# A change to a kernel

A Trainium2 kernel in raw Bass. Each change is traced through the code before it is run; then its result is given, and at the end why.

## The inputs

From the reference program:

~~~python
kernel_name = 'mk_perceiver_d1_seqx_r2_9a9650'
~~~

The reference program's inputs, by name, type and shape:

~~~text
x: float32 [16, 64, 512]
ctx_768: float32 [16, 1601, 384]
L0_xattn_ln1_g: float32 [512]
L0_xattn_ln1_b: float32 [512]
L0_xattn_ln2_g: float32 [384]
L0_xattn_ln2_b: float32 [384]
L0_xattn_Wq: float32 [512, 512]
L0_xattn_bq: float32 [512]
L0_xattn_Wk: float32 [384, 512]
L0_xattn_bk: float32 [512]
L0_xattn_Wv: float32 [384, 512]
L0_xattn_bv: float32 [512]
L0_xattn_Wo: float32 [512, 512]
L0_xattn_bo: float32 [512]
L0_attn_Wq: float32 [512, 512]
L0_attn_bq: float32 [512]
L0_attn_Wk: float32 [512, 512]
L0_attn_bk: float32 [512]
L0_attn_Wv: float32 [512, 512]
L0_attn_bv: float32 [512]
L0_attn_Wo: float32 [512, 512]
L0_attn_bo: float32 [512]
L0_attn_rel_emb: float32 [1023, 32]
L0_ffn_W1: float32 [2048, 512]
L0_ffn_b1: float32 [2048]
L0_ffn_W2: float32 [512, 2048]
L0_ffn_b2: float32 [512]
~~~

## The kernel

This version passes the check below. Parts that the changes do not touch are left out, as marked.

~~~python
from contextlib import ExitStack
import concourse.bass as bass
from concourse import mybir
F32 = mybir.dt.float32
F16 = mybir.dt.float16
BF16 = mybir.dt.bfloat16
ALU = mybir.AluOpType
ACT = mybir.ActivationFunctionType
AX = mybir.AxisListType
P = 128
def build_program(nc, A, out, dump=None):
    B, L, D = A["x"].shape
    _, S, DC = A["ctx_768"].shape
    E = A["L0_xattn_Wq"].shape[1]
    ROWS = B * L
    NT = ROWS // P
    KD, KC, KE = D // P, DC // P, E // P
    FT = S // P
    TAIL = S - FT * P
    NJ = FT + 1
# ... lines 21 to 24 left out
    SCALE = float(E) ** -0.5
    EPS = 1e-5
    ctx = ExitStack()
    with ctx:
        def sb(name, shape, dt=F32, stack=ctx):
            return stack.enter_context(nc.sbuf_tensor(name, shape, dt))
        def sem(name):
            return ctx.enter_context(nc.semaphore(name))
        bank = [ctx.enter_context(nc.psum_tensor(f"bank{i}", [P, 512], F32)) for i in range(2)]
        scores_ps = [ctx.enter_context(nc.psum_tensor(f"scores_ps{i}", [P, 1024], F32)) for i in range(2)]
        u_ps = ctx.enter_context(nc.psum_tensor("u_ps", [P, 512], F32))
        max_ps = ctx.enter_context(nc.psum_tensor("max_ps", [P, 512], F32))
        ones_f = sb("ones_f", [P, P])
        ident_f = sb("ident_f", [P, P])
# ... lines 39 to 41 left out
        x_sb = sb("x_sb", [P, NT, D])
        VEC = {}
        rows = 0
        for key, n in (("xattn_ln1_g", KD), ("xattn_ln1_b", KD), ("xattn_bq", KE), ("xattn_bk", KE),
                       ("xattn_ln2_g", KC), ("xattn_ln2_b", KC), ("xattn_bv", KE), ("attn_bq", KD),
                       ("attn_bk", KD), ("ffn_b1", A["L0_ffn_b1"].shape[0] // P)):
            VEC[key] = (rows, n)
            rows += n
        NVEC = rows
        vec_rows = sb("vec_rows", [NVEC, P])
        vec = sb("vec", [P, NVEC])
        vec_s = sb("vec_s", [P, NVEC])
        def cols(key, c):
            return vec_s[:, VEC[key][0] + c:VEC[key][0] + c + 1]
        def col(key, c):
            return vec[:, VEC[key][0] + c:VEC[key][0] + c + 1]
# ... lines 58 to 66 stand in the diff
        AREA = 172 * 1024
        area = sb("area", [P, AREA // 4])
        def carve(at, shape, dt=F32):
            size = 1
            for n in shape[1:]:
                size *= n
            size *= mybir.dt.size(dt)
            assert at % 4 == 0 and at + size <= AREA, (at, size)
            v = area[0:shape[0], at // 4:(at + size + 3) // 4]
            v = v if dt == F32 else v.bitcast(dt)
            if len(shape) > 2:
                letters = "abcde"[:len(shape) - 1]
                v = v.rearrange(f"p ({' '.join(letters)}) -> p {' '.join(letters)}", **{l: n for l, n in zip(letters[1:], shape[2:])})
            return v, at + (size + 3) // 4 * 4
        at = 0
# ... lines 82 to 89 stand in the diff
        DENSE_SMALL = at
        a_f, at = carve(at, [P, KC + 1, 512])
        ln_st = sb("ln_st", [P, NT, 6])
        ln_mv = sb("ln_mv", [P, NT, 2])
        ln_ve = sb("ln_ve", [P, NT])
        ln_r = sb("ln_r", [P, NT])
# ... lines 96 to 100 left out
        NPART = 3
        a_all, at = carve(at, [P, B, NPART * KC + 1, L], BF16)
        raw = pair([P, NJ, DC])
# ... lines 104 to 115 stand in the diff
        ve = pair([P, NJ])
# ... lines 117 to 123 stand in the diff
        mxa, at = carve(at, [P, L])
        mxb, at = carve(at, [P, L])
        mx, at = carve(at, [P, P])
        mq, at = carve(at, [L, 1])
        mbc, at = carve(at, [P, L])
        rz, at = carve(at, [P, L])
        F = A["L0_ffn_b1"].shape[0]
        KF = F // P
        H = D // A["L0_attn_rel_emb"].shape[1]
        DH = D // H
        HC = P // DH
        HP = H // 2
        REL = 2 * L
        MAXP = (A["L0_attn_rel_emb"].shape[0] + 1) // 2
        at = 0
        awq, at = carve(at, [P, KD, D])
        awk, at = carve(at, [P, KD, D])
        awv, at = carve(at, [P, KD, D])
        awo, at = carve(at, [P, KD, D])
        assert at <= DENSE_KEPT
        at = DENSE_SMALL
        w1T, at = carve(at, [P, KD, F], F16)
        w2T, at = carve(at, [P, KF, D], F16)
        rel_rows, at = carve(at, [REL, HC, DH])
        relbd, at = carve(at, [P, HC, REL])
        xbo, at = carve(at, [P, D])
        abo, at = carve(at, [P, D])
        fb2, at = carve(at, [P, D])
        abv, at = carve(at, [P, HP * DH])
        small, at = carve(at, [P, 64])
        BUF = at
        wraw, at = carve(at, [P, 4 * F])
        wneg, at = carve(at, [P, 4 * F], F16)
        wter, at = carve(at, [P, 4 * F], F16)
        at = BUF
        c2T, at = carve(at, [P, KC, P])
        yn, at = carve(at, [P, D])
        yT, at = carve(at, [P, KD, P])
        q2T, at = carve(at, [P, KD, P])
        kbd, at = carve(at, [P, KD, 2, HC, L])
        vbd, at = carve(at, [P, HP, 2, 2, DH])
        gs, at = carve(at, [P, H, REL])
        rsk, at = carve(at, [P, H, L])
        ssb, at = carve(at, [P, H, L])
        psb, at = carve(at, [P, H, L])
        ptT, at = carve(at, [P, HP, P])
        ctxT, at = carve(at, [P, KD, P])
        zn, at = carve(at, [P, D])
        zh, at = carve(at, [P, KD, P], F16)
        zl, at = carve(at, [P, KD, P], F16)
        gf, at = carve(at, [P, KF, P])
        gh, at = carve(at, [P, KF, P], F16)
        gl, at = carve(at, [P, KF, P], F16)
        xb2, at = carve(at, [P, D])
        ot, at = carve(at, [P, D])
        xc, at = carve(at, [P, D])
        zc, at = carve(at, [P, D])
# ... lines 181 to 184 left out
        ksc = sb("ksc", [P, KD])
        rows16, _ = carve(at, [P, 6, H]); at = _
        skew = nc.dram_tensor("skew", (P, H * REL), F32, kind="Internal").ap()
        anti_f = sb("anti_f", [P, P])
        ws, wr, ww = bank[0], bank[1], max_ps
        gbank = [scores_ps[1][:, 0:512], scores_ps[1][:, 512:1024]]
        names = """consts_ready ident_ready vec_loaded vec_T vec_ready x_loaded wq_loaded wk_loaded
            ln_stat ln_aggr ln_var ln_rstd ln_done xT_ready yT_out prep_ps prep_out uc_ready a_fp32 a_part
            xvo_loaded wo_ps wo_out sel_ready raw_tail_zero bn_done aggr_done var_ready negmu_ready rstd_ready nb_ready xn_done hi_ready lo_ready
            tp_ready evac_done score_done max_a max_b max_tail max_all maxT_ready maxq_ready maxbc_ready maxbc_copied
            sub_done exp_done ph_ready pl_ready pv_done rz_ready c_ready out_stored
            dense_loaded rows_loaded w_loaded zeros_done rel_ps rel_step ab_step sum_ps ternary_step turned_w_ps turned_w
            c2_ready o_ps o_taken yT_ps yT_taken q2_ps q2_taken k2_ps k2_taken v2_ps v2_taken
            g_ps g_taken g_stored r_loaded s_ps s_step clip_done radd_done rowmax_done rowsub_done rowexp_done rowsum_done
            inv_step pn_done pt_ps pt_taken ctx_ps ctx_taken ao_ps ao_taken zT_ps zh_taken zT_taken f_ps gelu_done
            gh_ready gl_ready0 gl_ready1 out_ps out_ready x1_step st1 ag1 va1 rs1 y_ready st2 ag2 va2 rs2 z_ready xb_ready
            xb2_ready stored ab2_step""".split()
        s = {n: sem(n) for n in names}
        raw_loaded = [[sem(f"raw_loaded{u}{g}") for g in range(NG)] for u in range(2)]
        acur_loaded = [sem(f"acur_loaded{u}") for u in range(2)]
# ... lines 205 to 211 stand in the diff
        OUT_S = OUT_WQT + KE
# ... lines 213 to 225 stand in the diff
            return (k, 0) if u == 1 else (k - 1, 1)
        def after(k, u):
            return (k, 1) if u == 0 else (k + 1, 0)
        def turned(u, j):
            return bank[(u + j) % 2][:, 0:KC * P].bitcast(F16).rearrange("p (h c k) -> p h c k", h=2, c=KC)
# ... lines 231 to 234 left out
        def at_least(eng, semaphore, value):
            if not (isinstance(value, int) and value <= 0):
                eng.wait_ge(semaphore, value)
        def wait_alone(eng, semaphore, value):
            eng.wait_ge(s["ident_ready"], 1)
# ... lines 240 to 245 left out
        def run_dense(eng, step):
            step(0, True, False, False)
            step(1, True, True, False)
            step(2, True, True, True)
            with eng.Fori(3, NT) as t:
                step(t, True, True, True)
            step(NT, False, True, True)
            step(NT + 1, False, False, True)
# ... lines 254 to 265 stand in the diff
                js = [j for j in GROUPS[g] if j < FT]
                sp.dma_start(raw[u][:, js[0]:js[-1] + 1, :], full[:, js[0]:js[-1] + 1, :]).then_inc(raw_loaded[u][g], 16)
                if g == NG - 1:
                    tail = ctx_in[n, FT * P:S, :] if isinstance(n, int) else ctx_in[bass.ds(n, 1), FT * P:S, :].squeeze(0)
# ... lines 270 to 275 stand in the diff
            for g in range(NG):
                load_group(1, 1, g)
            def load_a(n, u):
                sp.dma_start(acur[u][:, :, :], a_all[:, n, :, :] if isinstance(n, int) else
                             a_all[:, bass.ds(n, 1), :, :].squeeze(1)).then_inc(acur_loaded[u], 16)
            sp.wait_ge(s["a_part"], NAF)
            load_a(0, 0)
            load_a(1, 1)
            sp.wait_ge(s["a_part"], 2 * NAF)
            with sp.Fori(0, B // 2 - 1) as k:
                for u in range(2):
                    for g in range(NG):
                        wait_alone(sp, s["lo_ready"], NJ * 2 * k + NJ * u + GROUPS[g][-1] + 1)
                        load_group(2 * k + 2 + u, u, g)
                    wait_alone(sp, s["score_done"], NJ * 2 * k + NJ * (u + 1))
                    load_a(2 * k + 2 + u, u)
            sp.wait_ge(s["c_ready"], B)
            for dst, key in ((awq, "attn_Wq"), (awk, "attn_Wk"), (awv, "attn_Wv"), (awo, "attn_Wo")):
                sp.dma_start(dst, A["L0_" + key].rearrange("(c p) e -> p c e", p=P)).then_inc(s["dense_loaded"], 16)
            first_rel = MAXP - 1 - L
            for h in range(HC):
                sp.dma_start(rel_rows[:, h, :], A["L0_attn_rel_emb"][first_rel:first_rel + REL, :]).then_inc(s["rows_loaded"], 16)
            for dst, key in ((xbo, "xattn_bo"), (abo, "attn_bo"), (fb2, "ffn_b2")):
                sp.dma_start(dst, A["L0_" + key].partition_broadcast(P)).then_inc(s["rows_loaded"], 16)
            bv = A["L0_attn_bv"].rearrange("(hp two d) -> two hp d", two=2, d=DH)
            for v in range(2):
                sp.dma_start(abv[v * L:(v + 1) * L, :].rearrange("p (hp d) -> p hp d", d=DH), bv[v].partition_broadcast(L)).then_inc(s["rows_loaded"], 16)
            sp.dma_start(wraw[:, :].rearrange("p (c e) -> p c e", c=KF), A["L0_ffn_W1"].rearrange("(c p) e -> p c e", p=P)).then_inc(s["w_loaded"], 16)
            sp.wait_ge(s["ternary_step"], 5)
            sp.dma_start(wraw[:, :].rearrange("p (c e) -> p c e", c=KD), A["L0_ffn_W2"].rearrange("(c p) e -> p c e", p=P)).then_inc(s["w_loaded"], 16)
            def skew_store(t):
                at_least(sp, s["radd_done"], t)
                sp.wait_ge(s["g_taken"], KD * (t + 1))
                sp.dma_start(skew, gs.rearrange("p h r -> p (h r)")).then_inc(s["g_stored"], 16)
            def skew_load(t):
                sp.wait_ge(s["g_stored"], 16 * (t + 1))
                for v in range(2):
                    src = bass.AP(tensor=skew.tensor, offset=v * L * H * REL + L - 1, ap=[[H * REL - 1, L], [REL, H], [1, L]])
                    sp.dma_start(rsk[v * L:(v + 1) * L, :, :], src).then_inc(s["r_loaded"], 16)
# ... lines 315 to 326 left out
        def _(pool):
# ... lines 328 to 341 left out
            def rstd(k, u, g):
# ... lines 343 to 348 left out
                pool.tensor_tensor(nb[u][:, sl], nb[u][:, sl], rs[u][:, sl], ALU.mult).then_inc(s["nb_ready"], 1)
            def low_part(k, u, j):
# ... lines 351 to 353 left out
                pool.tensor_tensor(xl[u][0:m, j, :], raw[u][0:m, j, :], xh[u][0:m, j, :], ALU.subtract).then_inc(s["lo_ready"], 1)
            def p_low(k, u):
                n = 2 * k + u
                pool.wait_ge(s["ph_ready"], n + 1)
                pool.tensor_tensor(pl[u][:, :, :], pf[u][:, :, :], ph[u][:, :, :], ALU.subtract).then_inc(s["pl_ready"], 1)
            def step(k, u, first=False, last=False):
                for j in range(NJ):
                    low_part(k, u, j)
                    if j == 1:
                        rstd(k, u, 1)
                    if j == 5:
                        rstd(k, u, 2)
                    if j == 9 and not last:
                        rstd(*after(k, u), 0)
                    if j == 10 and not first:
# ... lines 369 to 375 stand in the diff
                step(k, 1)
            step(B // 2 - 1, 0)
            step(B // 2 - 1, 1, last=True)
            p_low(B // 2 - 1, 1)
            def pw(a, b, t, var, done):
                pool.wait_ge(s[var], t + 1)
                pool.tensor_tensor(sm(b), sm(a), minus_half[:, 0:1], ALU.pow).then_inc(s[done], 1)
            pool.affine_select(out=anti_f[:, :], in_=ones_f[:, :], compare_op=ALU.is_equal, fill=0.0, base=-(P - 1),
                               pattern=[[1, P]], channel_multiplier=1).then_inc(s["rel_step"], 1)
            pool.wait_ge(s["c_ready"], B)
            pool.wait_ge(s["rows_loaded"], 16 * (HC + 5))
            pool.tensor_tensor(xbo, xbo, xvo_bias, ALU.add).then_inc(s["xb_ready"], 1)
            pool.wait_ge(s["xb_ready"], 1)
            for t in range(NT):
                pool.tensor_tensor(x_sb[:, t, :], x_sb[:, t, :], xbo, ALU.add).then_inc(s["xb_ready"], 1)
            def dense(t, c1, c2, c3):
                if c1:
                    pw(VE1, RS1, t, "va1", "rs1")
                if c2:
# ... lines 395 to 397 left out
                    pool.tensor_tensor(xb2, zc, fb2, ALU.add).then_inc(s["xb2_ready"], 1)
            run_dense(pool, dense)
        @block.scalar
        def _(act):
            act.wait_ge(s["ident_ready"], 1)
            act.copy(ident_h[:, :], ident_f[:, :]).then_inc(s["ident_ready"], 1)
            act.copy(ones_h[:, :], ones_f[:, :]).then_inc(s["ident_ready"], 1)
# ... lines 405 to 464 stand in the diff
                act.wait_ge(s["nb_ready"], NG * n + GROUP_OF[j] + 1)
                act.activation(raw[u][0:m, j, :], raw[u][0:m, j, :], ACT.Identity, bias=nb[u][0:m, j:j + 1],
                               scale=rs[u][0:m, j:j + 1]).then_inc(s["xn_done"], 1)
            def high_part(k, u, j):
# ... lines 469 to 472 left out
                act.copy(xh[u][0:m, j, :], raw[u][0:m, j, :]).then_inc(s["hi_ready"], 1)
            def exps(k, u):
                n = 2 * k + u
                act.wait_ge(s["sub_done"], n + 1)
                act.activation(pf[u][:, :, :], pf[u][:, :, :], ACT.Exp, bias=0.0, scale=1.0).then_inc(s["exp_done"], 1)
            def p_high(k, u):
# ... lines 479 to 487 stand in the diff
                        exps(*before(k, u))
# ... lines 489 to 496 stand in the diff
            step(B // 2 - 1, 0)
            step(B // 2 - 1, 1)
            exps(B // 2 - 1, 1)
            p_high(B // 2 - 1, 1)
            def gelus(t, half):
                for f4 in range(2 * half, 2 * half + 2):
# ... lines 503 to 505 left out
                    for f in range(4):
                        act.activation(gf[:, 4 * f4 + f, :], FBANK[f4][:, f * P:(f + 1) * P], ACT.Gelu, bias=col("ffn_b1", 4 * f4 + f),
                                       scale=1.0).then_inc(s["gelu_done"], 1)
            def row_exp(t):
                act.wait_ge(s["rowsub_done"], t + 1)
                act.activation(psb, ssb, ACT.Exp, bias=0.0, scale=1.0).then_inc(s["rowexp_done"], 1)
# ... lines 512 to 516 left out
            def yT_out(t):
# ... lines 518 to 520 left out
            def qk_out(t):
# ... lines 522 to 525 left out
                for m in range(KD):
                    for h in range(HC):
                        act.activation(kbd[h * DH:(h + 1) * DH, m, :, h, :],
                                       ww[h * DH:(h + 1) * DH, m * P:(m + 1) * P].rearrange("p (b j) -> p b j", b=2), ACT.Identity,
                                       bias=ksc[h * DH:(h + 1) * DH, m:m + 1], scale=DH ** -0.5).then_inc(s["k2_taken"], 1)
# ... lines 531 to 558 left out
        def _(pe):
            pe.wait_ge(s["ident_ready"], 3)
            pe.wait_ge(s["vec_loaded"], 16 * len(VEC))
            pe.transpose(max_ps[:, 0:NVEC], vec_rows[:, :], ident_f[0:NVEC, 0:NVEC]).then_inc(s["vec_T"], 1)
            pe.wait_ge(s["wk_loaded"], 16)
            for e in range(KE):
                for c in range(KC):
                    ins = pe.transpose(tb[e][:, c * P:(c + 1) * P], wk[:, c, e * P:(e + 1) * P], ident_f[:, :])
                ins.then_inc(s["prep_ps"], 1)
            pe.wait_ge(s["wq_loaded"], 16)
            for e in range(KE):
                pe.wait_ge(s["prep_out"], e + 1)
                for c in range(KD):
                    ins = pe.transpose(tb[e][:, c * P:(c + 1) * P], wq[:, c, e * P:(e + 1) * P], ident_f[:, :])
                ins.then_inc(s["prep_ps"], 1)
            pe.wait_ge(s["vec_ready"], 2)
            for n, (w, vec_key, kk) in enumerate(((wk, "xattn_ln2_b", KC), (wq, "xattn_ln1_b", KD))):
                for e in range(KE):
                    for c in range(kk):
# ... lines 578 to 599 stand in the diff
                    pe.wait_ge(s["ln_done"], NT + t + 1)
                    at_least(pe, s["yT_out"], t - 2)
# ... lines 602 to 644 stand in the diff
                at_least(pe, s["evac_done"], NJ * n + j - 1)
                tp = turned(u, j)
                for h, src in enumerate((xh, xl)):
                    for c in range(KC):
                        ins = pe.transpose(tp[:, h, c, 0:m], src[u][0:m, j, c * P:(c + 1) * P], ident_h[0:m, 0:m])
                ins.then_inc(s["tp_ready"], 1)
            def scores(k, u, j):
                n, m = 2 * k + u, P if j < FT else TAIL
# ... lines 653 to 658 stand in the diff
                    w = min(BANKT, NJ - j)
                    o = scores_ps[u][:, j * L:(j + w) * L].rearrange("p (t q) -> p t q", t=w)
                    pe.matmul(o, sel_b[:, :], acur[u][:, NPART * KC, :].unsqueeze(1).to_broadcast([P, w, L]),
# ... lines 662 to 670 left out
            def turn_max(k, u):
                pe.wait_ge(s["max_all"], 2 * k + u + 1)
                pe.transpose(max_ps[:, 0:P], mx[:, :], ident_f[:, :]).then_inc(s["maxT_ready"], 1)
# ... lines 674 to 677 left out
            def products(k, u, js):
# ... lines 679 to 682 left out
                for j in js:
# ... lines 684 to 689 left out
                    for b in (ph, pl):
                        ins = pe.matmul(u_ps[:, KC * L:(KC + 1) * L], ones_h[0:m, :], b[u][0:m, j, :], start=False,
                                        stop=(j == NJ - 1 and b is pl), skip_group_check=True)
# ... lines 693 to 698 stand in the diff
                    elif done:
                        scores(*before(k, u), NJ - 1)
                    if done:
                        if j == 1:
                            turn_max(*before(k, u))
                        if j == 2:
# ... lines 705 to 710 stand in the diff
                step(k, 0)
                step(k, 1)
            step(B // 2 - 1, 0)
            step(B // 2 - 1, 1)
            scores(B // 2 - 1, 1, NJ - 1)
# ... lines 716 to 719 left out
            pe.wait_ge(s["c_ready"], B)
# ... lines 721 to 724 left out
            pe.transpose(ws[0:1, 256:384], sm(BMAX), ident_f[:, :]).then_inc(s["rel_ps"], 1)
# ... lines 726 to 873 left out
        def _(dve):
# ... lines 875 to 886 left out
            def variances(k, u, g):
# ... lines 888 to 890 left out
                dve.tensor_scalar(nb[u][:, sl], mv[u][:, sl, 0], -1.0, None, ALU.mult).then_inc(s["negmu_ready"], 1)
                dve.tensor_scalar(ve[u][:, sl], mv[u][:, sl, 1], EPS, None, ALU.add).then_inc(s["var_ready"], 1)
# ... lines 893 to 898 left out
            dve.wait_ge(s["vec_T"], 1)
            dve.tensor_copy(vec[:, :], max_ps[:, 0:NVEC]).then_inc(s["vec_ready"], 1)
            dve.tensor_scalar(vec_s[:, :], max_ps[:, 0:NVEC], SCALE, None, ALU.mult).then_inc(s["vec_ready"], 1)
# ... lines 902 to 904 left out
            def row_stats(i, h):
                src = (x_sb, y)[i]
                half = range(NT // 2 * h, NT // 2 * (h + 1))
                for t in half:
                    if i == 0:
                        dve.wait_ge(s["x_loaded"], 16 * (t + 1))
                    else:
                        dve.wait_ge(s["ln_done"], t + 1)
                    dve.bn_stats(ln_st[:, t, :], src[:, t, :]).then_inc(s["ln_stat"], 1)
                for t in half:
                    dve.wait_ge(s["ln_stat"], NT * i + t + 1)
                    dve.bn_aggr(ln_mv[:, t, :], ln_st[:, t, :]).then_inc(s["ln_aggr"], 1)
                dve.wait_ge(s["ln_aggr"], NT * i + half[-1] + 1)
                dve.tensor_scalar(ln_ve[:, half[0]:half[-1] + 1], ln_mv[:, half[0]:half[-1] + 1, 1], EPS, None, ALU.add).then_inc(s["ln_var"], 1)
            def row_norm(i, h):
                src = (x_sb, y)[i]
                dve.wait_ge(s["ln_rstd"], 2 * i + h + 1)
                for t in range(NT // 2 * h, NT // 2 * (h + 1)):
                    dve.tensor_scalar(y[:, t, :], src[:, t, :], ln_mv[:, t, 0:1], ln_r[:, t:t + 1], ALU.subtract,
                                      ALU.mult).then_inc(s["ln_done"], 1)
# ... lines 925 to 929 left out
            row_stats(1, 1)
# ... lines 931 to 955 stand in the diff
                    dve.wait_ge(s["bn_done"], NJ * (2 * ahead[0] + ahead[1]) + ahead[2] + 1)
                dve.wait_ge(s["tp_ready"], NJ * n + j + 1)
                at_least(dve, s["score_done"], NJ * n + j - 1)
# ... lines 959 to 988 left out
            def context(k, u):
# ... lines 990 to 993 left out
                dve.tensor_tensor(cT[:, :, bass.ds(n * L, L)], u_ps[:, 0:KC * L].rearrange("p (c q) -> p c q", q=L),
                                  rz[:, :].unsqueeze(1).to_broadcast([P, KC, L]), ALU.mult).then_inc(s["c_ready"], 1)
            def step(k, u, done=2, last=False):
                for j in range(NJ):
                    ahead = (k, u, NJ - 1) if j == 0 else None if last else (*after(k, u), j - 1)
                    if ahead:
                        stats(*ahead)
                    if done and j == 1:
                        max_rest(*before(k, u))
                    evacuate(k, u, j, ahead)
                    if ahead:
                        gather(*ahead)
                    if done:
                        if j == 1:
                            max_of_query(*before(k, u))
                        if j == 3:
                            copy_max(*before(k, u))
                            subtract_max(*before(k, u))
                    if j == 8 and done == 2:
# ... lines 1013 to 1020 stand in the diff
                step(k, 1)
            step(B // 2 - 1, 0)
            step(B // 2 - 1, 1, last=True)
            K = B // 2 - 1
# ... lines 1025 to 1035 left out
            dve.wait_ge(s["c_ready"], B)
            dve.wait_ge(s["pl_ready"], B)
            dve.tensor_reduce(sm(BMAX), vec[:, VEC["ffn_b1"][0]:VEC["ffn_b1"][0] + KF], AX.X, ALU.max, apply_absolute_value=True).then_inc(s["ab_step"], 1)
# ... lines 1039 to 1052 left out
            for w in range(2):
# ... lines 1054 to 1071 left out
                for o in range(nout):
                    for c8 in range(0, nin, 8 if nin > 4 else 4):
                        n8 = min(8, nin)
                        dve.wait_ge(s["turned_w_ps"], GW * w + i + 1)
                        dst = w1T[:, o, c8 * P:(c8 + n8) * P] if w == 0 else w2T[:, o, :]
# ... lines 1077 to 1081 left out
            def c2(t):
                at_least(dve, s["o_ps"], t)
                src = cT[:, :, t * P:(t + 1) * P] if isinstance(t, int) else cT[:, :, bass.ds(t * P, P)]
# ... lines 1085 to 1199 left out
~~~

## The check

Each version is built for the chip and then run in the instruction-level simulator with its race detector on. The run must end, and the outputs must be finite and agree with the reference within bounds. A version can fail by a data race, a semaphore race, a deadlock, NaN or inf, wrong values, a read of memory that it has not written, or a refusal by the build. The simulator fills memory that was never written with NaN and refuses most reads of bytes that still belong to an earlier tile.

## Change 1, to the kernel above

~~~diff
--- before.py
+++ after.py
@@ -58,9 +58,7 @@
         yT_all = sb("yT_all", [P, KD, ROWS])
         cT = yT_all[:, 0:KC, :]
         sel_b = sb("sel_b", [P, P], BF16)
-        s_vec = sb("s_vec", [P, KE])
         t_vec = sb("t_vec", [P, KE])
-        r_vec = sb("r_vec", [P, KD])
         u_const = sb("u_const", [P, KC])
         c_const = sb("c_const", [P, 1])
         sv_vec = sb("sv_vec", [P, KE])
@@ -82,8 +80,11 @@
         wq, at = carve(at, [P, KD, E])
         wk, at = carve(at, [P, KC, E])
         wqT, at = carve(at, [P, KE, D])
-        wkT, at = carve(at, [P, KE, DC])
-        wqk, at = carve(at, [P, KD, DC])
+        wkT, at = carve(at, [P, KE, DC + 1])
+        wqk, at = carve(at, [P, KD, DC + 1])
+        xwo, _ = carve(0, [P, KE, D])
+        xwv, _ = carve(KD * E * 4, [P, KC, E])
+        wvT, _ = carve((KD + KC) * E * 4, [P, KE, DC])
         DENSE_KEPT = at
         xwvo, at = carve(at, [P, KC, D])
         xvo_bias, at = carve(at, [P, D])
@@ -104,12 +105,8 @@
         y, _ = carve(at - NJ * DC * 4, [P, NT, D])
         xh, xl = [None, None], [None, None]
         for i in range(2):
-            xv_at = at
             xh[i], at = carve(at, [P, NJ, DC], F16)
             xl[i], at = carve(at, [P, NJ, DC], F16)
-        xwv, xv_at = carve(xv_at, [P, KC, E])
-        xwo, xv_at = carve(xv_at, [P, KE, D])
-        assert xv_at <= at
         xT = pair([P, 2, KC, P], F16)
         st = pair([P, NJ, 6])
         mv = pair([P, NJ, 2])
@@ -117,7 +114,6 @@
         rs = pair([P, NJ])
         nb = pair([P, NJ])
         acur = pair([P, NPART * KC + 1, L], BF16)
-        wvT, _ = carve(at, [P, KE, DC])
         pf = pair([P, NJ, L])
         ph = pair([P, NJ, L], F16)
         pl = pair([P, NJ, L], F16)
@@ -205,7 +201,6 @@
         ctx_in = A["ctx_768"]
         NAF = NPART * (KC + 1)
         tb = [scores_ps[0][:, 0:512], scores_ps[0][:, 512:1024], scores_ps[1][:, 0:512], scores_ps[1][:, 512:1024]]
-        ub = [tb, [bank[0], bank[1], max_ps, u_ps]]
         xb3 = [bank[0], bank[1], max_ps]
         OUT_WKT = KE
         OUT_WQT = OUT_WKT + KE
@@ -213,13 +208,13 @@
         OUT_T = OUT_S + KE
         OUT_QK = OUT_T + KD
         OUT_UC = OUT_QK + 1
-        OUT_R = OUT_UC + KD
-        OUT_C = OUT_R + 1
+        OUT_C = OUT_UC + 1
         WO_S = KE
         WO_VT = WO_S + KE
         WO_VO = WO_VT + KC
-        WO_B = WO_VO + 1
-        WOP = 1 + KE + KC + 1
+        FOLD_PIECES = KC + 1
+        PIECES = FOLD_PIECES + 1 + KE + KC + 1
+        piece_bank = [tb[2], tb[3], u_ps]
         FBANK = [wr, ww, wr, ww]
         GW = 2 * KD
         def before(k, u):
@@ -254,12 +249,12 @@
         block = ctx.enter_context(nc.Block())
         @block.sync
         def _(sp):
+            sp.dma_start(wk[:, :, :], A["L0_xattn_Wk"].rearrange("(c p) e -> p c e", p=P)).then_inc(s["wk_loaded"], 16)
+            sp.dma_start(wq[:, :, :], A["L0_xattn_Wq"].rearrange("(c p) e -> p c e", p=P)).then_inc(s["wq_loaded"], 16)
+            for key, (r, n) in VEC.items():
+                sp.dma_start(vec_rows[r:r + n, :], A["L0_" + key].rearrange("(c p) -> c p", p=P)).then_inc(s["vec_loaded"], 16)
             for t in range(NT):
                 sp.dma_start(x_sb[:, t, :], A["x"].rearrange("b l d -> (b l) d")[t * P:(t + 1) * P, :]).then_inc(s["x_loaded"], 16)
-            for key, (r, n) in VEC.items():
-                sp.dma_start(vec_rows[r:r + n, :], A["L0_" + key].rearrange("(c p) -> c p", p=P)).then_inc(s["vec_loaded"], 16)
-            sp.dma_start(wk[:, :, :], A["L0_xattn_Wk"].rearrange("(c p) e -> p c e", p=P)).then_inc(s["wk_loaded"], 16)
-            sp.dma_start(wq[:, :, :], A["L0_xattn_Wq"].rearrange("(c p) e -> p c e", p=P)).then_inc(s["wq_loaded"], 16)
             def load_group(n, u, g):
                 full = ctx_in[n, 0:FT * P, :] if isinstance(n, int) else ctx_in[bass.ds(n, 1), 0:FT * P, :].squeeze(0)
                 full = full.rearrange("(p j) d -> p j d", j=FT)
@@ -270,6 +265,7 @@
                     sp.dma_start(raw[u][0:TAIL, FT, :], tail).then_inc(raw_loaded[u][g], 16)
             for g in range(NG):
                 load_group(0, 0, g)
+            sp.wait_ge(s["prep_ps"], 2 * KE + KD + 4)
             sp.dma_start(xwv, A["L0_xattn_Wv"].rearrange("(c p) e -> p c e", p=P)).then_inc(s["xvo_loaded"], 16)
             sp.dma_start(xwo, A["L0_xattn_Wo"].rearrange("(c p) e -> p c e", p=P)).then_inc(s["xvo_loaded"], 16)
             sp.wait_ge(s["xT_ready"], NT)
@@ -369,7 +365,6 @@
                         p_low(*before(k, u))
             rstd(0, 0, 0)
             step(0, 0, first=True)
-            pool.wait_ge(s["wo_ps"], WOP)
             step(0, 1)
             with pool.Fori(1, B // 2 - 1) as k:
                 step(k, 0)
@@ -405,60 +400,53 @@
             act.wait_ge(s["vec_ready"], 2)
             for e in range(KE):
                 act.wait_ge(s["prep_ps"], e + 1)
-                act.copy(wkT[:, e, :], tb[e][:, 0:DC]).then_inc(s["prep_out"], 1)
+                act.copy(wkT[:, e, 0:DC], tb[e][:, 0:DC]).then_inc(s["prep_out"], 1)
             for e in range(KE):
                 act.wait_ge(s["prep_ps"], KE + e + 1)
                 act.copy(wqT[:, e, :], tb[e]).then_inc(s["prep_out"], 1)
             act.wait_ge(s["prep_ps"], 2 * KE + 2)
             for e in range(KE):
-                act.activation(s_vec[:, e:e + 1], u_ps[:, e:e + 1], ACT.Identity, bias=col("xattn_bk", e), scale=1.0).then_inc(s["prep_out"], 1)
+                act.activation(wkT[:, e, DC:DC + 1], u_ps[:, e:e + 1], ACT.Identity, bias=col("xattn_bk", e), scale=1.0).then_inc(s["prep_out"], 1)
             act.wait_ge(s["prep_ps"], 2 * KE + 2)
             for e in range(KE):
                 act.activation(t_vec[:, e:e + 1], u_ps[:, KE + e:KE + e + 1], ACT.Identity, bias=col("xattn_bq", e), scale=1.0).then_inc(s["prep_out"], 1)
             for c in range(KD):
                 act.wait_ge(s["prep_ps"], 2 * KE + 3 + c)
-                act.activation(wqk[:, c, :], tb[c][:, 0:DC], ACT.Identity, bias=0.0, scale=col("xattn_ln1_g", c)).then_inc(s["prep_out"], 1)
-            act.wait_ge(s["prep_ps"], 2 * KE + KD + 5)
+                act.activation(wqk[:, c, :], tb[c][:, 0:DC + 1], ACT.Identity, bias=0.0, scale=col("xattn_ln1_g", c)).then_inc(s["prep_out"], 1)
+            act.wait_ge(s["prep_ps"], 2 * KE + KD + 4)
             act.copy(u_const[:, :], u_ps[:, 8:8 + KC]).then_inc(s["prep_out"], 1)
-            act.wait_ge(s["prep_ps"], 2 * KE + KD + 4)
-            for c in range(KD):
-                act.activation(r_vec[:, c:c + 1], u_ps[:, 12 + c:13 + c], ACT.Identity, bias=0.0, scale=col("xattn_ln1_g", c)).then_inc(s["prep_out"], 1)
-            act.wait_ge(s["prep_ps"], 2 * KE + KD + 5)
             act.copy(c_const[:, :], u_ps[:, 16:17]).then_inc(s["prep_out"], 1)
             def rows_out(h):
                 for t in range(NT // 2 * h, NT // 2 * (h + 1)):
                     act.wait_ge(s["xT_ready"], t + 1)
                     act.copy(yT_all[:, :, t * P:(t + 1) * P], xb3[t % 3][:, :].rearrange("p (c r) -> p c r", c=KD)).then_inc(s["yT_out"], 1)
-            def parts_out(h):
+            def parts_out(h, part):
                 HB = 512 // L
-                for part in range(NPART):
-                    for c in range(KC + 1):
-                        i = (KC + 1) * part + c
-                        act.wait_ge(s["a_fp32"], NAF * h + i + 1)
-                        if c < KC:
-                            dst = a_all[:, h * HB:(h + 1) * HB, KC * part + c, :]
-                            act.copy(dst, a_f[:, c, :].rearrange("p (b l) -> p b l", l=L)).then_inc(s["a_part"], 1)
-                        else:
-                            r = slice((0, 64, 96)[part], P)
-                            act.copy(a_all[r, h * HB:(h + 1) * HB, NPART * KC, :],
-                                     a_f[r, c, :].rearrange("p (b l) -> p b l", l=L)).then_inc(s["a_part"], 1)
-            def xvo_out():
-                act.wait_ge(s["wo_ps"], 1)
-                for e in range(KE):
-                    act.activation(sv_vec[:, e:e + 1], tb[3][:, e:e + 1], ACT.Identity, bias=col("xattn_bv", e), scale=1.0).then_inc(s["wo_out"], 1)
-                for e in range(KE):
-                    act.wait_ge(s["wo_ps"], e + 2)
-                    act.copy(wvT[:, e, :], tb[e][:, P:P + DC]).then_inc(s["wo_out"], 1)
-                for m in range(KC):
-                    act.wait_ge(s["wo_ps"], KE + m + 2)
-                    act.activation(xwvo[:, m, :], tb[m], ACT.Identity, bias=0.0, scale=col("xattn_ln2_g", m)).then_inc(s["wo_out"], 1)
-                act.wait_ge(s["wo_ps"], WOP)
-                act.copy(xvo_bias, tb[3]).then_inc(s["wo_out"], 1)
+                for c in range(KC + 1):
+                    act.wait_ge(s["a_fp32"], NAF * h + (KC + 1) * part + c + 1)
+                    if c < KC:
+                        dst = a_all[:, h * HB:(h + 1) * HB, KC * part + c, :]
+                        act.copy(dst, a_f[:, c, :].rearrange("p (b l) -> p b l", l=L)).then_inc(s["a_part"], 1)
+                    else:
+                        r = slice((0, 64, 96)[part], P)
+                        act.copy(a_all[r, h * HB:(h + 1) * HB, NPART * KC, :],
+                                 a_f[r, c, :].rearrange("p (b l) -> p b l", l=L)).then_inc(s["a_part"], 1)
+            def piece_out(i):
+                src = piece_bank[i % 3]
+                i -= FOLD_PIECES
+                act.wait_ge(s["wo_ps"], i + 1)
+                if i == 0:
+                    for e in range(KE):
+                        act.activation(sv_vec[:, e:e + 1], src[:, e:e + 1], ACT.Identity, bias=col("xattn_bv", e), scale=1.0).then_inc(s["wo_out"], 1)
+                elif i <= KE:
+                    act.copy(wvT[:, i - 1, :], src[:, 0:DC]).then_inc(s["wo_out"], 1)
+                elif i <= KE + KC:
+                    act.activation(xwvo[:, i - KE - 1, :], src[:, :], ACT.Identity, bias=0.0,
+                                   scale=col("xattn_ln2_g", i - KE - 1)).then_inc(s["wo_out"], 1)
+                else:
+                    act.copy(xvo_bias, src[:, :]).then_inc(s["wo_out"], 1)
             rows_out(0)
             rows_out(1)
-            parts_out(0)
-            parts_out(1)
-            xvo_out()
             def norm(k, u, j):
                 n = 2 * k + u
                 m = P if j < FT else TAIL
@@ -479,9 +467,19 @@
                 n = 2 * k + u
                 act.wait_ge(s["exp_done"], n + 1)
                 act.copy(ph[u][:, :, :], pf[u][:, :, :]).then_inc(s["ph_ready"], 1)
-            def step(k, u, first=False):
+            def step(k, u, first=False, extra=None):
                 for j in range(NJ):
                     norm(k, u, j)
+                    if extra == 0:
+                        if j in (3, 4, 5):
+                            parts_out(0, j - 3)
+                        if j - 3 >= FOLD_PIECES:
+                            piece_out(j - 3)
+                    if extra == 1:
+                        if j < 3:
+                            piece_out(NJ + j - 3)
+                        if j in (3, 6, 9):
+                            parts_out(1, j // 3 - 1)
                     if j >= 1:
                         high_part(k, u, j - 1)
                     if j == 8 and not first:
@@ -489,8 +487,8 @@
                     if j == 9 and not first:
                         p_high(*before(k, u))
                 high_part(k, u, NJ - 1)
-            step(0, 0, first=True)
-            step(0, 1)
+            step(0, 0, first=True, extra=0)
+            step(0, 1, extra=1)
             with act.Fori(1, B // 2 - 1) as k:
                 step(k, 0)
                 step(k, 1)
@@ -578,22 +576,18 @@
                         ins = pe.matmul(u_ps[:, KE * n + e:KE * n + e + 1], w[:, c, e * P:(e + 1) * P], col(vec_key, c),
                                         start=(c == 0), stop=(c == kk - 1))
                 ins.then_inc(s["prep_ps"], 1)
-            pe.wait_ge(s["prep_out"], OUT_WQT)
+            pe.wait_ge(s["prep_out"], OUT_S)
             for c in range(KD):
                 for e in range(KE):
-                    ins = pe.matmul(tb[c][:, 0:DC], wqT[:, e, c * P:(c + 1) * P], wkT[:, e, :], start=(e == 0), stop=(e == KE - 1))
+                    ins = pe.matmul(tb[c][:, 0:DC + 1], wqT[:, e, c * P:(c + 1) * P], wkT[:, e, :], start=(e == 0), stop=(e == KE - 1))
                 ins.then_inc(s["prep_ps"], 1)
             pe.wait_ge(s["prep_out"], OUT_T)
             for m in range(KC):
                 for e in range(KE):
                     ins = pe.matmul(u_ps[:, 8 + m:9 + m], wkT[:, e, m * P:(m + 1) * P], t_vec[:, e:e + 1], start=(e == 0), stop=(e == KE - 1))
             ins.then_inc(s["prep_ps"], 1)
-            for c in range(KD):
-                for e in range(KE):
-                    ins = pe.matmul(u_ps[:, 12 + c:13 + c], wqT[:, e, c * P:(c + 1) * P], s_vec[:, e:e + 1], start=(e == 0), stop=(e == KE - 1))
-            ins.then_inc(s["prep_ps"], 1)
             for e in range(KE):
-                ins = pe.matmul(u_ps[:, 16:17], t_vec[:, e:e + 1].to_broadcast([P, P]), s_vec[:, e:e + 1], start=(e == 0), stop=(e == KE - 1))
+                ins = pe.matmul(u_ps[:, 16:17], t_vec[:, e:e + 1].to_broadcast([P, P]), wkT[:, e, DC:DC + 1], start=(e == 0), stop=(e == KE - 1))
             ins.then_inc(s["prep_ps"], 1)
             def turn_rows(h):
                 for t in range(NT // 2 * h, NT // 2 * (h + 1)):
@@ -602,43 +596,47 @@
                     for c in range(KD):
                         ins = pe.transpose(xb3[t % 3][:, c * P:(c + 1) * P], y[:, t, c * P:(c + 1) * P], ident_f[:, :])
                     ins.then_inc(s["xT_ready"], 1)
-            def fold(h):
-                pe.wait_ge(s["yT_out"], NT // 2 * (h + 1))
-                pe.wait_ge(s["prep_out"], OUT_C)
-                rhs = [yT_all[:, c, h * 512:(h + 1) * 512] for c in range(KD)]
-                for m in range(KC):
-                    for c in range(KD):
-                        ins = pe.matmul(ub[h][m][:, :], wqk[:, c, m * P:(m + 1) * P], rhs[c], start=(c == 0), stop=(c == KD - 1))
-                    ins.then_inc(s["uc_ready"], 1)
+            def fold(h, m, dst):
+                if m == 0:
+                    pe.wait_ge(s["yT_out"], NT // 2 * (h + 1))
+                    pe.wait_ge(s["prep_out"], OUT_C)
                 for c in range(KD):
-                    ins = pe.matmul(ub[h][KC][:, :], r_vec[:, c:c + 1].to_broadcast([P, P]), rhs[c], start=(c == 0), stop=(c == KD - 1))
+                    w = wqk[:, c, m * P:(m + 1) * P] if m < KC else wqk[:, c, DC:DC + 1].to_broadcast([P, P])
+                    ins = pe.matmul(dst[:, :], w, yT_all[:, c, h * 512:(h + 1) * 512], start=(c == 0), stop=(c == KD - 1))
                 ins.then_inc(s["uc_ready"], 1)
+            def piece(i):
+                dst = piece_bank[i % 3]
+                if i < 2:
+                    pe.wait_ge(s["a_fp32"], KC + 1)
+                elif 3 <= i < 3 + FOLD_PIECES:
+                    pe.wait_ge(s["a_fp32"], NAF + i - 2)
+                elif i >= 3 + FOLD_PIECES:
+                    pe.wait_ge(s["wo_out"], KE + i - 3 - FOLD_PIECES)
+                if i < FOLD_PIECES:
+                    fold(1, i, dst)
+                    return
+                i -= FOLD_PIECES
+                if i == 0:
+                    pe.wait_ge(s["xvo_loaded"], 32)
+                    for e in range(KE):
+                        for c in range(KC):
+                            ins = pe.matmul(dst[:, e:e + 1], xwv[:, c, e * P:(e + 1) * P], col("xattn_ln2_b", c), start=(c == 0), stop=(c == KC - 1))
+                elif i <= KE:
+                    for c in range(KC):
+                        ins = pe.transpose(dst[:, c * P:(c + 1) * P], xwv[:, c, (i - 1) * P:i * P], ident_f[:, :])
+                elif i <= KE + KC:
+                    m = i - KE - 1
+                    pe.wait_ge(s["wo_out"], WO_VT)
+                    for e in range(KE):
+                        ins = pe.matmul(dst[:, :], wvT[:, e, m * P:(m + 1) * P], xwo[:, e, :], start=(e == 0), stop=(e == KE - 1))
+                else:
+                    for e in range(KE):
+                        ins = pe.matmul(dst[:, :], sv_vec[:, e:e + 1].to_broadcast([P, P]), xwo[:, e, :], start=(e == 0), stop=(e == KE - 1))
+                ins.then_inc(s["wo_ps"], 1)
             turn_rows(0)
-            fold(0)
+            for m in range(KC + 1):
+                fold(0, m, tb[m])
             turn_rows(1)
-            fold(1)
-            pe.wait_ge(s["xvo_loaded"], 32)
-            pe.wait_ge(s["a_fp32"], KC + 1)
-            for e in range(KE):
-                for c in range(KC):
-                    ins = pe.matmul(tb[3][:, e:e + 1], xwv[:, c, e * P:(e + 1) * P], col("xattn_ln2_b", c), start=(c == 0), stop=(c == KC - 1))
-            ins.then_inc(s["wo_ps"], 1)
-            for e in range(KE):
-                if e == KE - 1:
-                    pe.wait_ge(s["wo_out"], WO_S)
-                for c in range(KC):
-                    ins = pe.transpose(tb[e][:, (c + 1) * P:(c + 2) * P], xwv[:, c, e * P:(e + 1) * P], ident_f[:, :])
-                ins.then_inc(s["wo_ps"], 1)
-            pe.wait_ge(s["wo_out"], WO_VT)
-            for m in range(KC):
-                for e in range(KE):
-                    ins = pe.matmul(tb[m], wvT[:, e, m * P:(m + 1) * P], xwo[:, e, :], start=(e == 0), stop=(e == KE - 1))
-                ins.then_inc(s["wo_ps"], 1)
-            for e in range(KE):
-                ins = pe.matmul(tb[3], sv_vec[:, e:e + 1].to_broadcast([P, P]), xwo[:, e, :], start=(e == 0), stop=(e == KE - 1))
-            ins.then_inc(s["wo_ps"], 1)
-            pe.wait_ge(s["a_fp32"], NAF + KC + 1)
-            pe.wait_ge(s["wo_out"], WO_B)
             def turn(k, u, j):
                 n, m = 2 * k + u, P if j < FT else TAIL
                 pe.wait_ge(s["lo_ready"], NJ * n + j + 1)
@@ -653,6 +651,9 @@
                 if j == 0:
                     if isinstance(n, int) and n == 0:
                         pe.wait_ge(s["sel_ready"], 4)
+                        pe.wait_ge(s["a_fp32"], KC + 1)
+                    if isinstance(n, int) and n == 1:
+                        pe.wait_ge(s["wo_out"], WO_VO + 1)
                     at_least(pe, s["sub_done"], n - 1)
                     pe.wait_ge(acur_loaded[u], 16 * (k + 1))
                 if j % BANKT == 0:
@@ -693,6 +694,8 @@
                     ins.then_inc(s["pv_done"], 1)
             def step(k, u, done=2):
                 for j in range(NJ):
+                    if isinstance(k, int) and k == 0 and u == 0 and j == 0:
+                        pe.wait_ge(s["yT_out"], NT)
                     turn(k, u, j)
                     if j >= 1:
                         scores(k, u, j - 1)
@@ -705,6 +708,8 @@
                             spread_max(*before(k, u))
                     if j in PV_AT and PV_AT[j][0] <= done:
                         products(*back(k, u, PV_AT[j][0]), PV_AT[j][1])
+                    if not done:
+                        piece(j)
             step(0, 0, done=0)
             step(0, 1, done=1)
             with pe.Fori(1, B // 2 - 1) as k:
@@ -931,25 +936,26 @@
             row_norm(1, 0)
             row_norm(1, 1)
             early_stats()
-            def parts(h):
+            def weights(h, c, src):
+                dve.wait_ge(s["uc_ready"], (KC + 1) * h + c + 1)
+                at_least(dve, s["a_part"], NAF * h)
+                if c < KC:
+                    ins = dve.tensor_scalar(a_f[:, c, :], src[:, :], u_const[:, c:c + 1], cols("xattn_ln2_g", c), ALU.add, ALU.mult)
+                else:
+                    ins = dve.tensor_scalar(a_f[:, c, :], src[:, :], c_const[:, :], SCALE, ALU.add, ALU.mult)
+                ins.then_inc(s["a_fp32"], 1)
+            def leave(h, part):
                 HB = 512 // L
                 for c in range(KC + 1):
-                    dve.wait_ge(s["uc_ready"], (KC + 1) * h + c + 1)
-                    at_least(dve, s["a_part"], NAF * h)
-                    if c < KC:
-                        ins = dve.tensor_scalar(a_f[:, c, :], ub[h][c][:, :], u_const[:, c:c + 1], cols("xattn_ln2_g", c), ALU.add, ALU.mult)
-                    else:
-                        ins = dve.tensor_scalar(a_f[:, c, :], ub[h][c][:, :], c_const[:, :], SCALE, ALU.add, ALU.mult)
-                    ins.then_inc(s["a_fp32"], 1)
-                for part in range(1, NPART):
-                    for c in range(KC + 1):
-                        dve.wait_ge(s["a_part"], NAF * h + (KC + 1) * (part - 1) + c + 1)
-                        r = slice(0, P) if c < KC else slice((0, 64, 96)[part], P)
-                        f = a_f[r, c, :].rearrange("p (b l) -> p b l", l=L)
-                        dve.tensor_tensor(f, f, a_all[r, h * HB:(h + 1) * HB, KC * (part - 1) + c if c < KC else NPART * KC, :],
-                                          ALU.subtract).then_inc(s["a_fp32"], 1)
-            parts(0)
-            parts(1)
+                    dve.wait_ge(s["a_part"], NAF * h + (KC + 1) * (part - 1) + c + 1)
+                    r = slice(0, P) if c < KC else slice((0, 64, 96)[part], P)
+                    f = a_f[r, c, :].rearrange("p (b l) -> p b l", l=L)
+                    dve.tensor_tensor(f, f, a_all[r, h * HB:(h + 1) * HB, KC * (part - 1) + c if c < KC else NPART * KC, :],
+                                      ALU.subtract).then_inc(s["a_fp32"], 1)
+            for c in range(KC + 1):
+                weights(0, c, tb[c])
+            for part in range(1, NPART):
+                leave(0, part)
             def evacuate(k, u, j, ahead):
                 n, m = 2 * k + u, P if j < FT else TAIL + 1
                 if ahead:
@@ -1013,8 +1019,11 @@
                         context(*back(k, u, 2))
                     if j == 9:
                         max_first(k, u)
+                    if done == 0 and 1 <= j <= FOLD_PIECES:
+                        weights(1, j - 1, piece_bank[(j - 1) % 3])
+                    if done == 1 and j in (3, 6):
+                        leave(1, j // 3)
             step(0, 0, done=0)
-            dve.wait_ge(s["wo_ps"], WOP)
             step(0, 1, done=1)
             with dve.Fori(1, B // 2 - 1) as k:
                 step(k, 0)
~~~

### Trace

1. Hunks in order, no judgement yet.
 - Lines 58–89: `s_vec` and `r_vec` go. `wkT` and `wqk` gain a column DC. `xwo`, `xwv`, `wvT` move onto `wq`, `wk`, `wqT`.
 - Lines 104–119: the old overlays of these three inside `xh`/`xl` and behind `acur`, on `pf`, go.
 - Lines 205–225: new OUT_/WO_ counts, `FOLD_PIECES`, `PIECES`, `piece_bank` = tb[2], tb[3], u_ps.
 - SP: weights load first, and a `prep_ps` wait precedes `xwv`/`xwo`.
 - Pool: the WOP wait goes.
 - ACT: s goes into `wkT`; `parts_out(h, part)` and `piece_out` run inside `step(0,0)` and `step(0,1)`.
 - PE: the QK matmul has DC+1 columns; `fold(1)` and the Wo/Wv work become `piece(j)` in `step(0,0)`; new waits guard scores and turns.
 - DVE: `parts` splits into `weights` and `leave`. Half 1 moves into `step(0,0)` (j = 1..FOLD_PIECES) and `step(0,1)` (j = 3, 6).

2. Sizes. `turn_rows` and the 512-column halves give D = 512, KD = 4, NT = 8. The old `if e == KE - 1` wait guarding tb[3] gives KE = 4. KC = 3 fits the four-entry `ub`, so DC = 384, NAF = 12, FOLD_PIECES = 4, PIECES = 13. The dense code's pairs of L rows give L = 64, B = 16. ACT calls `piece_out(NJ+j-3)` up to NJ-1, which fits NJ = 13.

3. Overlays. `wq` is 8192 bytes at 0, `wk` 6144 at 8192, `wqT` 8192 at 14336. `xwo` (8192), `xwv` (6144) and `wvT` (6144) fit exactly or with room. Could the loads overwrite live data? `sp.wait_ge(s["prep_ps"], 2 * KE + KD + 4)` asks for 16. PE increments 8 (transposes), 2, 4, 1, 1 = 16, and the last comes after every read of `wq`, `wk`, `wqT`. The Trainium skill's TensorE page states that matmuls start and complete in program order. Closed. The area grows by 32 bytes at most, and DENSE_KEPT only rises.

4. Prep counts. Is the new column of `wkT` written before it is read? ACT increments `prep_out` 4, 4, 4 (column DC), 4 (t), and PE waits OUT_S = 12 before QK. The 385 fp32 columns fit a 512-column bank. OUT_T = 16, OUT_QK = 20, OUT_C = 22, and ACT makes 4 + 1 + 1 after 16. The values of r become column DC of `wqk`, scaled by ln1_g as before. Closed.

5. PSUM reuse of pieces. Pieces 0 and 1 wait `a_fp32` >= 4, so DVE has read tb[2] and tb[3]. Piece 2 uses `u_ps`, last read before OUT_C, which fold waits on. Piece 3 waits 13, piece 6 waits 16, each being the `weights` that read the same bank three pieces earlier. Piece 7 waits `wo_out` >= 4 (sv, piece 4), and piece 12 waits 9 (`piece_out(9)`). `scores(0,1,0)` waits WO_VO + 1 = 12, the full count, before scores_ps[1] is overwritten. `turn(0,0,0)` follows `yT_out` >= 8, which frees bank[0] and bank[1]. No conflict appears.

6. Progress through `step(0,0)`. DVE's `leave(0,1)` waits `a_part` >= 4, from ACT j = 3; `leave(0,2)` waits up to 8, from ACT j = 4; ACT j = 5 then makes 12. ACT needs norms 0..5, whose statistics come from `early_stats` (its body is left out). SP then passes `a_part` >= 12 and loads both `acur`, so PE scores proceed. `weights(1,0)` at DVE j = 1 waits `a_part` >= 12 and `uc_ready` >= 5 from `piece(0)`. `piece(9)` waits WO_VT = 8, reached at ACT j = 11 from `piece_out(8)`, whose PE piece comes earlier. This step can finish.

7. Progress through `step(0,1)`. ACT's `parts_out(1,0)` at j = 3 brings `a_part` to 16 after `a_fp32` = 16. `parts_out(1,1)` at j = 6 needs `leave(1,1)` from DVE j = 3. `parts_out(1,2)` at j = 9 needs `leave(1,2)` from DVE j = 6. So `a_part` = 24 requires DVE to pass j = 6 of `step(0,1)`.

8. Who waits for `a_part` = 24? SP holds, unchanged, `sp.wait_ge(s["a_part"], 2 * NAF)` directly before `with sp.Fori(0, B // 2 - 1) as k:`. All loads of batch 2 onward, `load_group(2 * k + 2 + u, u, g)`, are inside that loop. Before it only batches 0 and 1 are loaded.

9. Does DVE need batch 2 before j = 6 of `step(0,1)`? The line is `ahead = (k, u, NJ - 1) if j == 0 else None if last else (*after(k, u), j - 1)`. For k = 0, u = 1: j = 0 gives (0, 1, 12), which is loaded. j = 1 gives `after(0,1)` = (1, 0) with tile 0, that is n = 2, in raw[0]. Then `stats(*ahead)` runs at the top of j = 1, before `leave(1,1)` at j = 3. The body of `stats` is left out, but its source is raw[0] refilled with batch 2, whose sole writer is the SP loop.

10. Follow the cycle. DVE at `step(0,1)`, j = 1 waits for batch 2's group 0 in raw[0]. SP issues that load only after `a_part` >= 24. ACT adds the last eight increments at j = 6 and j = 9, after `leave(1,1)` and `leave(1,2)`. Those sit behind DVE's j = 1 in the same queue, which the Trainium skill's PSUM page calls strict FIFO. ACT stops with `a_part` at 16, or 12 if it stalls earlier.

11. Could another path break it? In the old code `parts(1)` finished before any step, so the SP wait was met early. Other SP commands ahead of the loop load only `raw` for batches 0 and 1 and `acur`. `raw` is a pair, so no third buffer holds batch 2. Were `stats` to skip the load wait, it would read raw[0] early, and that would be a race instead; a working pipeline needs the wait.

12. Weighing. Banks, overlays and counts close. The moved half-1 parts form a closed ring SP → ACT → DVE → SP on every schedule, reached at the second step before any output. The forecast is that the run will stop with the engines waiting on each other.

Verdict before the run: it deadlocks (chance of passing: 5 in 100).

### Result

The version failed with a semaphore race.

~~~text
SemaphoreRace: DVE (I-6075) waits for semaphore $105 x_loaded >= 16, which can be met by SP (I-64) (incremented it to 16) and also by SP (I-71) (incremented it to 128): on hardware the wait may pass after either.
~~~

## Why change 1 failed

Another version passed the same check. Against the failing version:

~~~diff
--- before.py
+++ after.py
@@ -184,7 +184,7 @@
         anti_f = sb("anti_f", [P, P])
         ws, wr, ww = bank[0], bank[1], max_ps
         gbank = [scores_ps[1][:, 0:512], scores_ps[1][:, 512:1024]]
-        names = """consts_ready ident_ready vec_loaded vec_T vec_ready x_loaded wq_loaded wk_loaded
+        names = """consts_ready ident_ready vec_loaded vec_T vec_ready wq_loaded wk_loaded
             ln_stat ln_aggr ln_var ln_rstd ln_done xT_ready yT_out prep_ps prep_out uc_ready a_fp32 a_part
             xvo_loaded wo_ps wo_out sel_ready raw_tail_zero bn_done aggr_done var_ready negmu_ready rstd_ready nb_ready xn_done hi_ready lo_ready
             tp_ready evac_done score_done max_a max_b max_tail max_all maxT_ready maxq_ready maxbc_ready maxbc_copied
@@ -197,6 +197,7 @@
             xb2_ready stored ab2_step""".split()
         s = {n: sem(n) for n in names}
         raw_loaded = [[sem(f"raw_loaded{u}{g}") for g in range(NG)] for u in range(2)]
+        x_loaded = [sem(f"x_loaded{h}") for h in range(2)]
         acur_loaded = [sem(f"acur_loaded{u}") for u in range(2)]
         ctx_in = A["ctx_768"]
         NAF = NPART * (KC + 1)
@@ -254,7 +255,7 @@
             for key, (r, n) in VEC.items():
                 sp.dma_start(vec_rows[r:r + n, :], A["L0_" + key].rearrange("(c p) -> c p", p=P)).then_inc(s["vec_loaded"], 16)
             for t in range(NT):
-                sp.dma_start(x_sb[:, t, :], A["x"].rearrange("b l d -> (b l) d")[t * P:(t + 1) * P, :]).then_inc(s["x_loaded"], 16)
+                sp.dma_start(x_sb[:, t, :], A["x"].rearrange("b l d -> (b l) d")[t * P:(t + 1) * P, :]).then_inc(x_loaded[t // (NT // 2)], 16)
             def load_group(n, u, g):
                 full = ctx_in[n, 0:FT * P, :] if isinstance(n, int) else ctx_in[bass.ds(n, 1), 0:FT * P, :].squeeze(0)
                 full = full.rearrange("(p j) d -> p j d", j=FT)
@@ -277,14 +278,17 @@
             sp.wait_ge(s["a_part"], NAF)
             load_a(0, 0)
             load_a(1, 1)
-            sp.wait_ge(s["a_part"], 2 * NAF)
-            with sp.Fori(0, B // 2 - 1) as k:
+            def load_next(k):
                 for u in range(2):
                     for g in range(NG):
                         wait_alone(sp, s["lo_ready"], NJ * 2 * k + NJ * u + GROUPS[g][-1] + 1)
                         load_group(2 * k + 2 + u, u, g)
                     wait_alone(sp, s["score_done"], NJ * 2 * k + NJ * (u + 1))
                     load_a(2 * k + 2 + u, u)
+            load_next(0)
+            sp.wait_ge(s["a_part"], 2 * NAF)
+            with sp.Fori(1, B // 2 - 1) as k:
+                load_next(k)
             sp.wait_ge(s["c_ready"], B)
             for dst, key in ((awq, "attn_Wq"), (awk, "attn_Wk"), (awv, "attn_Wv"), (awo, "attn_Wo")):
                 sp.dma_start(dst, A["L0_" + key].rearrange("(c p) e -> p c e", p=P)).then_inc(s["dense_loaded"], 16)
@@ -912,7 +916,7 @@
                 half = range(NT // 2 * h, NT // 2 * (h + 1))
                 for t in half:
                     if i == 0:
-                        dve.wait_ge(s["x_loaded"], 16 * (t + 1))
+                        dve.wait_ge(x_loaded[h], 16 * (NT // 2))
                     else:
                         dve.wait_ge(s["ln_done"], t + 1)
                     dve.bn_stats(ln_st[:, t, :], src[:, t, :]).then_inc(s["ln_stat"], 1)
~~~

The message names the semaphore and both increments. All eight x loads add 16 to one semaphore, `.then_inc(s["x_loaded"], 16)`, I-64 bringing it to 16 and I-71 to 128. DVE meanwhile runs `dve.wait_ge(s["x_loaded"], 16 * (t + 1))`. The Trainium skill's DMA page supplies the rule: DMAs in flight on one semaphore can fill each other's count, because the engines finish independently. So `>= 16` may pass on parts of later loads before tile 0 has landed.

The change moved these loads behind `wk`, `wq` and the `VEC` rows. Previously x was issued first, and DVE's `dve.wait_ge(s["vec_T"], 1)` hung on row loads issued later on the same queue. Why the checker accepted the old order is not shown. After the move it no longer accepted the wait.

The repair makes `x_loaded = [sem(f"x_loaded{h}") for h in range(2)]`, increments `x_loaded[t // (NT // 2)]`, and waits `16 * (NT // 2)` = 64, everything that semaphore ever receives. That is a cure.

A chip could be harmed: `bn_stats` may read an `x_sb` tile before it lands. The same page says completion is not FIFO per issuing engine, so issue order alone did not make the old order safe; whether the row loads that DVE indirectly waited for covered every engine is not shown here, and it was not run on a chip.

The trace in hindsight. No step visited the x loads. Step 1 noted "weights load first" for SP; step 3 took up only the `xwv`/`xwo` wait from that queue, and the reorder was assumed harmless. Step 11 is false where it says that the other SP commands ahead of the loop load only `raw` and `acur`: the x tiles, `wk`, `wq`, the `VEC` rows, `xwv` and `xwo` are loaded there too. The printed line `dve.wait_ge(s["x_loaded"], 16 * (t + 1))`, beside eight increments of 16 on one semaphore, would have shown the hazard. Asking which waits stood before it would have led to `vec_loaded` and `vec_T`.

The ring in steps 8 to 11 follows from the printed lines: SP holds at `2 * NAF` = 24 while DVE, at j = 1 of `step(0,1)`, needs batch 2. No run reached it, because the race was reported first. The passing version does not have it: `load_next(0)` stands before that wait, and its `load_a(2, 0)` and `load_a(3, 1)` read only half 0, covered by `a_part` >= 12. Step 12's forecast failed because it took the ring as the outcome of the run without checking the earlier waits. The piece and `prep_out` counts recheck correctly.

To carry over. When a change reorders DMA issues, list each semaphore that several of those DMAs share and check that every wait on it asks for the full total, or that each increment it does not count is ordered after the wait or after the increments it counts, or that the waits standing before it already show the increments landed.
